# A change to a kernel

A Trainium2 kernel in raw Bass. Each change is traced through the code before it is run; then its result is given, and at the end why.

## The inputs

From the reference program:

~~~python
kernel_name = 'mk_xattn_seq_d4_seqx_r8_3c2079'
~~~

The reference program's inputs, by name, type and shape:

~~~text
x: float32 [8, 128, 256]
ctx_2048: float32 [8, 128, 256]
mask_Bx1xSxS2_ff0: float32 [8, 1, 128, 128]
mask_1x1xSxS2_fc1: float32 [1, 1, 128, 128]
mask_Bx1xSxS2_ff1: float32 [8, 1, 128, 128]
L0_xattn_Wqkv0: float32 [3072, 128]
L0_xattn_Wqkv1: float32 [3072, 128]
L0_xattn_Winj0: float32 [3072, 128]
L0_xattn_Winj1: float32 [3072, 128]
L0_xattn_Wo: float32 [128, 1024]
L0_xattn_bo: float32 [128]
L0_xattn_r_w_bias: float32 [16, 64]
L1_xattn_Wq: float32 [256, 256]
L1_xattn_bq: float32 [256]
L1_xattn_Wk: float32 [256, 64]
L1_xattn_bk: float32 [64]
L1_xattn_Wv: float32 [256, 64]
L1_xattn_bv: float32 [64]
L1_xattn_Wo: float32 [256, 256]
L1_xattn_bo: float32 [256]
L1_xattn_gamma: float32 [256]
L1_xattn_beta: float32 [256]
L2_xattn_ln1_scale: float32 [256]
L2_xattn_ln1_offset: float32 [256]
L2_xattn_wq1: float32 [256, 2048]
L2_xattn_bq1: float32 [2048]
L2_xattn_wk1: float32 [256, 2048]
L2_xattn_bk1: float32 [2048]
L2_xattn_wv1: float32 [256, 2048]
L2_xattn_bv1: float32 [2048]
L2_xattn_wo1: float32 [2048, 256]
L2_xattn_bo1: float32 [256]
L2_xattn_bias_k1: float32 [1, 1, 16, 128]
L2_xattn_bias_v1: float32 [1, 1, 16, 128]
L2_xattn_ln2_scale: float32 [256]
L2_xattn_ln2_offset: float32 [256]
L2_xattn_wq2: float32 [256, 2048]
L2_xattn_bq2: float32 [2048]
L2_xattn_wk2: float32 [256, 2048]
L2_xattn_bk2: float32 [2048]
L2_xattn_wv2: float32 [256, 2048]
L2_xattn_bv2: float32 [2048]
L2_xattn_wo2: float32 [2048, 256]
L2_xattn_bo2: float32 [256]
L2_xattn_bias_k2: float32 [1, 1, 16, 128]
L2_xattn_bias_v2: float32 [1, 1, 16, 128]
L2_xattn_ln_mlp_scale: float32 [256]
L2_xattn_ln_mlp_offset: float32 [256]
L2_xattn_w_fc1: float32 [256, 1024]
L2_xattn_b_fc1: float32 [1024]
L2_xattn_w_fc2: float32 [1024, 256]
L2_xattn_b_fc2: float32 [256]
L3_xattn_ln1_s: float32 [256]
L3_xattn_ln1_b: float32 [256]
L3_xattn_w_qkv: float32 [256, 768]
L3_xattn_b_qkv: float32 [768]
L3_xattn_w_ao: float32 [256, 256]
L3_xattn_b_ao: float32 [256]
L3_xattn_ln2_s: float32 [256]
L3_xattn_ln2_b: float32 [256]
L3_xattn_w_q: float32 [256, 256]
L3_xattn_b_q: float32 [256]
L3_xattn_w_kv: float32 [256, 512]
L3_xattn_b_kv: float32 [512]
L3_xattn_w_co: float32 [256, 256]
L3_xattn_b_co: float32 [256]
L3_xattn_ln3_s: float32 [256]
L3_xattn_ln3_b: float32 [256]
L3_xattn_w1: float32 [256, 1024]
L3_xattn_b1: float32 [1024]
L3_xattn_w2: float32 [1024, 256]
L3_xattn_b2: float32 [256]
~~~

## The kernel

This version passes the check below. Parts that the changes do not touch are left out, as marked.

~~~python
from contextlib import ExitStack
import numpy as np
import concourse.bass as bass
from concourse import mybir
F32 = mybir.dt.float32
F32R = mybir.dt.float32r
ALU = mybir.AluOpType
ACT = mybir.ActivationFunctionType
AX = mybir.AxisListType
P = 128
B = 8
D = 256
KC = D // P
T = B * P
NPAIR = 8
# ... lines 16 to 18 left out
COLS = {}
# ... lines 20 to 28 left out
class Shared:
    def __init__(self, nc, ctx, ins):
        self.nc, self.ctx, self.ins = nc, ctx, ins
        self.shared = {}
        def sb(name, shape, dtype=F32):
            return ctx.enter_context(nc.sbuf_tensor(name, shape, dtype))
        with nc.sbuf_tensor("big", [P, 8192], F32) as big:
            self.big = big
        self.split = sb("split_sources", [P, 2, 2, KC, T], F32R)
        self.wS = sb("split_pair_weights", [P, 2, 3 * KC * D], F32R)
        self.x = sb("x_residual", [P, B, D])
        self.hT = sb("hT", [P, KC, T])
        self.cT = sb("ctxT", [P, KC, T])
        self.qT = sb("qT", [P, 2 * T])
        self.kT = sb("kT", [P, 2 * B * (P + 1)])
# ... lines 44 to 50 left out
        self.wA = sb("weights_a", [P, 2048])
        self.wB = sb("weights_b", [P, 2 * D + 2])
# ... lines 53 to 55 left out
        self.rows = sb("bias_rows", [P, len(ROWS), D])
        self.bv = sb("value_bias_rows", [P, 2, D])
# ... lines 58 to 71 left out
    def row(self, name):
        return self.rows[:, ROWS.index(name), :]
    def col(self, name):
        at, n = COLS[name]
        return self.cols[:, at:at + n]
# ... lines 77 to 85 left out
    def sem(self, name):
        return self.ctx.enter_context(self.nc.semaphore(name))
class Count:
    def __init__(self, sem, base):
        self.sem, self.base = sem, base
def wait(e, count, value):
    if isinstance(count, Count):
        e.wait_ge(count.sem, count.base + value)
    else:
        e.wait_ge(count, value)
class Ring:
    def __init__(self, kinds, depth):
        self.kinds, self.depth = kinds, depth
# ... lines 99 to 106 left out
class Layer0:
    SCALE = 64 ** -0.5
    PACK = 12 * P + 1
    def __init__(self, g):
# ... lines 111 to 113 left out
        self.w_loaded = s("l0_pair_weights_loaded")
        self.wo_loaded = s("l0_wo_loaded")
        self.consts_set = s("l0_key_zeros_set")
        self.s_full = s("l0_s_bank_full")
        self.s_free = s("l0_s_bank_free")
        self.v_full = s("l0_values_in_bank")
        self.v_ready = s("l0_values_ready")
# ... lines 121 to 125 left out
        self.acc_done = s("l0_acc_units_done")
# ... lines 127 to 147 left out
        self.wo = g.wB[:, 0:P]
# ... lines 149 to 151 left out
        self.bo = g.col("l0_bo")
        self.eps = g.eps[:, 0:1]
    def sp(self, e):
        g, ins = self.g, self.g.ins
        e.dma_start(self.z, ins["x_dbl"].rearrange("p (b l) -> p b l", b=B)).then_inc(self.loaded, 16)
        e.dma_start(g.wA[:, 0:self.PACK], ins["l0_w"][0]).then_inc(self.w_loaded, 16)
        e.dma_start(self.u, ins["ctx_dbl"].rearrange("p (b l) -> p b l", b=B)).then_inc(self.loaded, 16)
        e.dma_start(g.consts[:, :], ins["consts"]).then_inc(self.loaded, 16)
        e.dma_start(g.cols[:, :], ins["cols"]).then_inc(self.loaded, 16)
        e.dma_start(self.wo, ins["l0_wo"][0]).then_inc(self.wo_loaded, 16)
        e.dma_start(g.cT[:, :, :], ins["ctxT"]).then_inc(self.loaded, 16)
        e.dma_start(g.rows[:, :, :].rearrange("p r n -> p (r n)"),
                    ins["rows"].broadcast_to([P, len(ROWS) * D])).then_inc(self.loaded, 16)
        def pair(p):
            e.wait_ge(self.v_ready, 8 * p)
            e.wait_ge(self.s_free, 24 * p - 16)
            e.dma_start(g.wA[:, 0:self.PACK], self.at(ins["l0_w"], p)).then_inc(self.w_loaded, 16)
            e.wait_ge(self.acc_done, 8 * p)
            e.dma_start(self.wo, self.at(ins["l0_wo"], p)).then_inc(self.wo_loaded, 16)
        with e.Fori(1, NPAIR) as p:
            pair(p)
    @staticmethod
    def at(array, p):
        return array[bass.ds(p, 1)].rearrange("a p n -> (a p) n")
    def pe(self, e):
# ... lines 177 to 183 left out
        def project_qk(p):
            e.wait_ge(self.w_loaded, 16 * (p + 1))
            n = 0
            for q in range(2):
                for chunk in range(2):
                    for half in range(2):
# ... lines 190 to 194 left out
                        mm.then_inc(self.s_full, 1)
                        n += 1
        def project_v(b, p):
            if b >= 2:
                e.wait_ge(self.v_ready, 8 * p + b - 1)
# ... lines 200 to 206 left out
        def scores(u, it, p):
# ... lines 208 to 210 left out
            e.matmul(bank[it][:, :], self.qT[:, u, it * P:it * P + P],
                     self.kz[:, u, :, :], start=True, stop=True).then_inc(self.s_full, 1)
        def transposes(u, jt, p):
            if jt == 0:
                e.wait_ge(self.norm0, 8 * p + u + 1)
                e.wait_ge(self.norm1, 8 * p + u + 1)
                if u == 0:
                    e.wait_ge(self.v_ready, 8 * p + 7)
# ... lines 219 to 227 left out
        def context(u, h, p):
            if h == 0:
                if u == 0:
                    e.wait_ge(self.v_ready, 8 * p + 8)
# ... lines 232 to 240 left out
        def output(u, p, first):
            e.wait_ge(self.ctx, 8 * p + u + 1)
            if u == 0:
                e.wait_ge(self.wo_loaded, 16 * (p + 1))
            e.matmul(g.acc[u // 2][:, (u % 2) * D:(u % 2) * D + D], self.wo, g.cx[:, u % 2, :],
                     start=first and u % 2 == 0, stop=True, skip_group_check=True)\
                .then_inc(self.acc_done, 1)
# ... lines 248 to 295 left out
    def act(self, e):
        g = self.g
        bank = g.pS
        def evacuate_qk(p):
            n = 0
            for q in range(2):
                for chunk in range(2):
                    for half in range(2):
                        e.wait_ge(self.s_full, 24 * p + n + 1)
# ... lines 305 to 313 left out
        def exps(u, it, p):
            e.wait_ge(self.nmax, 16 * p + 2 * u + it + 1)
            e.wait_ge(self.s_full, 24 * p + 8 + 2 * u + it + 1)
# ... lines 317 to 319 left out
            for h in range(2):
                i = e.activation(self.E[:, u % 4, it, h, :], bank[it][:, h * D:h * D + D], ACT.Exp,
                                 bias=self.st[:, 1, u % 4, it, h:h + 1], scale=self.SCALE,
# ... lines 323 to 355 left out
    def dve(self, e):
        g = self.g
        bank = g.pS
        def maxes(u, it, p):
            e.wait_ge(self.s_full, 24 * p + 8 + 2 * u + it + 1)
# ... lines 361 to 380 left out
        def evacuate_c(u, p):
            e.wait_ge(self.c_full, 8 * p + u + 1)
            if not (isinstance(p, int) and p == 0 and u < 2):
                e.wait_ge(self.acc_done, 8 * p + u - 1)
            e.tensor_copy(g.cx[:, u % 2, :], g.pC[:, 0:D]).then_inc(self.ctx, 1)
        def evacuate_v(b, p):
            e.wait_ge(self.v_full, 8 * p + b + 1)
            e.tensor_copy(g.v[:, b, :], (g.pT, g.pC)[b % 2][:, 0:D]).then_inc(self.v_ready, 1)
# ... lines 389 to 415 left out
        for c in range(4):
            e.wait_ge(self.acc_done, 8 * (NPAIR - 1) + 2 * c + 2)
# ... lines 418 to 433 left out
    def pool(self, e):
        g = self.g
        e.memset(self.kz[64:128, :, 0, :], 0.0).then_inc(self.consts_set, 1)
        e.wait_ge(self.consts_set, 1)
        e.memset(self.kz[0:64, :, 1, :], 0.0).then_inc(self.consts_set, 1)
        e.wait_ge(self.consts_set, 2)
        e.memset(self.eps, 1e-5).then_inc(self.consts_set, 1)
        e.wait_ge(self.consts_set, 3)
        e.memset(g.eps[:, 1:2], -0.5).then_inc(self.consts_set, 1)
        def pair(p):
            for u in range(B):
                e.wait_ge(self.rec, 16 * p + 2 * u + 1)
                e.tensor_tensor(self.E[:, u % 4, 0, :, :], self.E[:, u % 4, 0, :, :],
                                self.st[:, 3, u % 4, 0, :].unsqueeze(2).broadcast_to([P, 2, D]),
                                ALU.mult).then_inc(self.norm0, 1)
        pair(0)
        with e.Fori(1, NPAIR) as p:
            pair(p)
class NormT:
    def __init__(self, g, name, dst, x_ready, prev, norm=None, split=False):
        self.g, self.dst, self.x_ready, self.prev, self.norm = g, dst, x_ready, prev, norm
        self.split = split
        if split:
            (self.hi, self.lo) = g.counts("norm_t_split", high_ready=B, low_ready=B)
        (self.stats, self.aggr, self.veps, self.rstd, self.h, self.t_full, self.done) = g.counts(
            "norm_t" if norm else "plain_t", stats_ready=B, mean_var_ready=B, var_eps_ready=B, rstd_ready=B,
            normalised_ready=B, transposed_in_bank=B, transposed_ready=B)
        self.bn = g.st[:, 64:112].rearrange("p (b k) -> p b k", b=B)
        self.mv = g.st[:, 112:128].rearrange("p (b k) -> p b k", b=B)
        self.ve = g.st[:, 128:136]
        self.rs = g.st[:, 136:144]
        self.banks = [g.pT, g.pC]
    def sp(self, e):
        pass
    def dve(self, e):
# ... lines 469 to 471 left out
        for b in range(B + 3):
# ... lines 473 to 484 left out
            if 1 <= b <= B:
# ... lines 486 to 489 left out
                e.tensor_scalar(g.hn[:, c % 4, :], g.x[:, c, :], self.mv[:, c, 0:1],
                                self.rs[:, c:c + 1], ALU.subtract, ALU.mult).then_inc(self.h.sem, 1)
    def pool(self, e):
        g = self.g
        if not self.norm:
            return
        for b in range(B):
            wait(e, self.aggr, b + 1)
            e.tensor_scalar(self.ve[:, b:b + 1], self.mv[:, b, 1:2], 1e-5, None, ALU.add)\
                .then_inc(self.veps.sem, 1)
            wait(e, self.veps, b + 1)
            e.tensor_tensor(self.rs[:, b:b + 1], self.ve[:, b:b + 1], g.eps[:, 1:2], ALU.pow)\
                .then_inc(self.rstd.sem, 1)
            wait(e, self.rstd, b + 1)
    def pe(self, e):
        g = self.g
        for sem, value in self.prev:
            wait(e, sem, value)
        for b in range(B):
            if self.norm:
                wait(e, self.h, b + 1)
            else:
                wait(e, self.x_ready[0], self.x_ready[1](b))
            if b >= 2:
                wait(e, self.done, b - 1)
            for c in range(KC):
                src = g.hn[:, b % 4, c * P:c * P + P] if self.norm else g.x[:, b, c * P:c * P + P]
                mm = e.transpose(self.banks[b % 2][:, c * P:c * P + P], src, g.ident)
            mm.then_inc(self.t_full.sem, 1)
# ... lines 519 to 537 left out
    def read_x(self):
        return (self.h, B) if self.norm else (self.t_full, B)
    def drained(self):
        return [(self.done, B)] + ([(self.hi, B), (self.lo, B)] if self.split else [])
class SplitContext:
    def __init__(self, g, free):
        self.g, self.free = g, free
        self.hi, self.lo = g.sem("context_high_ready"), g.sem("context_low_ready")
    def sp(self, e):
        pass
    pe = pool = sp
    def act(self, e):
        g = self.g
        for sem, value in self.free:
            wait(e, sem, value)
        for c in range(KC):
            for half in range(2):
                ts = slice(half * HALF, half * HALF + HALF)
                e.activation(g.split[:, 0, 0, c, ts], g.cT[:, c, ts], ACT.Copy).then_inc(self.hi, 1)
    def dve(self, e):
        g = self.g
        for c in range(KC):
            for half in range(2):
                ts = slice(half * HALF, half * HALF + HALF)
                e.wait_ge(self.hi, 2 * c + half + 1)
                e.tensor_tensor(g.split[:, 0, 1, c, ts], g.cT[:, c, ts],
                                g.split[:, 0, 0, c, ts].bitcast(F32), ALU.subtract).then_inc(self.lo, 1)
    def drained(self):
        return [(self.lo, 4)]
class Project:
    def __init__(self, g, name, prev, w_loaded, q_src, kv_src, wq, wk, wv, bq, bk, bv, groups):
        self.g, self.prev, self.w_loaded = g, prev, w_loaded
        self.srcs, self.ws, self.bs = (q_src, kv_src), (wq, wk), (bq, bk)
        self.kv_src, self.wv, self.bv, self.groups = kv_src, wv, bv, groups
        (self.full, self.qk, self.vs, self.ones) = g.counts(
            "project", projection_in_bank=16, q_k_ready=8, v_ready=B, v_ones_set=2)
        self.qT = g.qT[:, :].rearrange("p (m t) -> p m t", m=2)
        self.kT = g.kT[:, 0:2 * T].rearrange("p (m t) -> p m t", m=2)
        self.vx = g.big[:, 4096:8192].rearrange("p (b g n) -> p b g n", b=B, g=4)
        self.banks = g.acc
    def sp(self, e):
        pass
    def pe(self, e):
        for sem, value in self.prev + self.w_loaded:
            wait(e, sem, value)
        n = 0
        for which in range(2):
            for m in range(2):
                for half in range(2):
                    if n >= 4:
                        wait(e, self.qk, n - 3)
# ... lines 589 to 596 left out
        for b in range(B):
            if b < 4:
                wait(e, self.qk, 5 + b)
# ... lines 600 to 605 left out
    def act(self, e):
        n = 0
        for which, dst in enumerate((self.qT, self.kT)):
            for m in range(2):
                for half in range(2):
                    wait(e, self.full, n + 1)
                    e.activation(dst[:, m, half * HALF:half * HALF + HALF], self.banks[n % 4][:, :],
                                 ACT.Identity, bias=self.bs[which][:, m:m + 1]).then_inc(self.qk.sem, 1)
# ... lines 614 to 623 left out
    def pool(self, e):
        for sem, value in self.prev:
            wait(e, sem, value)
        e.memset(self.vx[:, :, 0:self.groups, 64:65], 1.0).then_inc(self.ones.sem, 1)
        wait(e, self.ones, 1)
        e.memset(self.vx[:, :, 0:self.groups, 65:128], 0.0).then_inc(self.ones.sem, 1)
    def drained(self):
        return [(self.qk, 8), (self.vs, B), (self.ones, 2)]
class SmallHeads:
    def __init__(self, g, name, prev, hd, scale, multiply, masks_ready):
        self.g, self.prev, self.hd, self.scale, self.multiply = g, prev, hd, scale, multiply
# ... lines 635 to 649 left out
        self.kT = g.kT[:, 0:2 * T].rearrange("p (m t) -> p m t", m=2)
# ... lines 651 to 660 left out
    def sp(self, e):
        pass
# ... lines 663 to 665 left out
    def pool(self, e):
        for sem, value in self.prev + self.masks_ready:
            wait(e, sem, value)
        for n in range(self.N + 1):
            if n < self.N:
                b, _, m, h = self.unit(n)
                if n >= 3:
                    wait(e, self.s_full, n - 2)
                e.tensor_tensor(self.km[:, n % 3], self.kT[:, m, b * P:b * P + P].unsqueeze(1)
                                .broadcast_to([P, 4, P]),
                                self.heads[:, h:h + 4].unsqueeze(2).broadcast_to([P, 4, P]),
                                ALU.mult).then_inc(self.keys.sem, 1)
            if self.multiply and n >= 1:
                k = n - 1
                b = self.unit(k)[0]
                wait(e, self.scaled, k + 1)
                e.tensor_tensor(self.sm[:, k % 4], self.sm[:, k % 4], self.amask(b), ALU.subtract)\
                    .then_inc(self.masked.sem, 1)
# ... lines 684 to 689 left out
    def pe(self, e):
        g = self.g
        for sem, value in self.prev:
            wait(e, sem, value)
        for s in range(self.N + 4):
            if s < self.N:
# ... lines 696 to 700 left out
                e.matmul(self.bS[n % 2][:, :], self.qT[:, m, b * P:b * P + P], self.km[:, n % 3],
                         start=True, stop=True).then_inc(self.s_full.sem, 1)
# ... lines 703 to 721 left out
    def act(self, e):
        for s in range(self.N + 2):
# ... lines 724 to 729 left out
            if n < self.N:
# ... lines 731 to 733 left out
                for j in range(4):
                    i = e.activation(self.E[:, n % 4, j, :], self.sm[:, n % 4, j, :], ACT.Exp,
                                     bias=self.mn[:, n % 4, j:j + 1], scale=-1.0)
                i.then_inc(self.exp.sem, 1)
    def dve(self, e):
        g, hd = self.g, self.hd
        for sem, value in self.masks_ready:
            wait(e, sem, value)
        for s in range(self.N + 5):
            n = s
            if n < self.N:
                b = self.unit(n)[0]
                wait(e, self.s_full, n + 1)
# ... lines 747 to 759 left out
            if n >= 0:
# ... lines 761 to 767 left out
                step, first = (P, hd * gr) if hd == 8 else (P + hd, 0)
# ... lines 769 to 773 left out
    def drained(self):
        return [(self.done, self.N), (self.pt, self.N)]
class OutProject:
    def __init__(self, g, name, prev, heads, wo, bo, x_read, w_loaded):
        self.g, self.prev, self.heads, self.wo, self.bo = g, prev, heads, wo, bo
        self.x_read, self.w_loaded = x_read, w_loaded
        (self.xb, self.t_full, self.cx, self.o_full, self.x) = g.counts(
            "out_project", x_plus_bias_ready=B, transposed_in_bank=B, contextT_ready=B,
            output_in_bank=B, x_ready=B)
        self.bT = [g.acc[2], g.acc[3]]
        self.bO = [g.pS[0], g.pS[1]]
    def sp(self, e):
        pass
    def pool(self, e):
        pass
    def add_bias(self, e):
        wait(e, *self.x_read)
# ... lines 791 to 793 left out
    def pe(self, e):
        g = self.g
        for sem, value in self.prev + self.w_loaded:
            wait(e, sem, value)
        for s in range(B + 1):
            if s < B:
                b = s
                if b >= 2:
                    wait(e, self.cx, b - 1)
                for c in range(KC):
                    mm = e.transpose(self.bT[b % 2][:, c * P:c * P + P], g.v[:, b, c * P:c * P + P],
                                     g.ident)
                mm.then_inc(self.t_full.sem, 1)
            b = s - 1
            if b >= 0:
                wait(e, self.cx, b + 1)
                if b >= 2:
                    wait(e, self.x, b - 1)
                for c in range(KC):
                    mm = e.matmul(self.bO[b % 2][:, 0:D], g.cx[:, b % 2, c * P:c * P + P],
                                  self.wo[:, c, :], start=c == 0, stop=c == KC - 1)
                mm.then_inc(self.o_full.sem, 1)
# ... lines 816 to 829 left out
    def drained(self):
        return [(self.x, B), (self.cx, B)]
class NormRows:
    def __init__(self, g, name, x_ready, eps, gamma, beta):
        self.g, self.x_ready, self.eps, self.gamma, self.beta = g, x_ready, eps, gamma, beta
        (self.stats, self.aggr, self.veps, self.rstd, self.h, self.scaled, self.x) = g.counts(
            "norm_rows", stats_ready=B, mean_var_ready=B, var_eps_ready=B, rstd_ready=B,
            normalised_ready=B, scaled_ready=B, x_ready=B)
        self.bn = g.st[:, 64:112].rearrange("p (b k) -> p b k", b=B)
        self.mv = g.st[:, 112:128].rearrange("p (b k) -> p b k", b=B)
        self.ve = g.st[:, 128:136]
        self.rs = g.st[:, 136:144]
    def sp(self, e):
        pass
    pe = act = sp
    def dve(self, e):
        g = self.g
        for b in range(B + 1):
# ... lines 848 to 852 left out
            if b >= 1:
                c = b - 1
                wait(e, self.rstd, c + 1)
                e.tensor_scalar(g.x[:, c, :], g.x[:, c, :], self.mv[:, c, 0:1],
                                self.rs[:, c:c + 1], ALU.subtract, ALU.mult).then_inc(self.h.sem, 1)
    def pool(self, e):
        g = self.g
        for b in range(B):
            wait(e, self.aggr, b + 1)
            e.tensor_scalar(self.ve[:, b:b + 1], self.mv[:, b, 1:2], self.eps, None, ALU.add)\
                .then_inc(self.veps.sem, 1)
            wait(e, self.veps, b + 1)
            e.tensor_tensor(self.rs[:, b:b + 1], self.ve[:, b:b + 1], g.eps[:, 1:2], ALU.pow)\
                .then_inc(self.rstd.sem, 1)
            wait(e, self.h, b + 1)
            e.tensor_tensor(g.x[:, b, :], g.x[:, b, :], self.gamma, ALU.mult).then_inc(self.scaled.sem, 1)
            wait(e, self.scaled, b + 1)
            e.tensor_tensor(g.x[:, b, :], g.x[:, b, :], self.beta, ALU.add).then_inc(self.x.sem, 1)
            wait(e, self.x, b + 1)
class Mlp:
    def __init__(self, g, name, prev, func, b1, b2, x_read, ins_names, w_free):
        self.g, self.prev, self.func, self.b1, self.b2, self.x_read = g, prev, func, b1, b2, x_read
        self.ins_names, self.w_free = ins_names, w_free
        (self.w_loaded, self.xb, self.f_full, self.gelu, self.o_full, self.x) = g.counts(
            "mlp", weights_loaded=32, x_plus_bias_ready=B, hidden_in_bank=16,
            gelu_ready=16, output_in_bank=B, x_ready=B)
        self.gT = g.big[:, :].rearrange("p (f t) -> p f t", f=8)
        self.bO = [g.pS[0], g.pS[1], g.pT, g.pC]
    def sp(self, e):
        pass
    def load(self, e):
        g = self.g
        for sem, value in self.w_free:
            wait(e, sem, value)
        e.dma_start(g.w1[:, :, :], g.ins[self.ins_names[0]]).then_inc(self.w_loaded.sem, 16)
        e.dma_start(g.w2[:, :, :], g.ins[self.ins_names[1]]).then_inc(self.w_loaded.sem, 16)
    def pool(self, e):
        wait(e, *self.x_read)
        for b in range(B):
            e.tensor_tensor(self.g.x[:, b, :], self.g.x[:, b, :], self.b2, ALU.add)\
                .then_inc(self.xb.sem, 1)
    def pe(self, e):
        g = self.g
        for sem, value in self.prev:
            wait(e, sem, value)
        wait(e, self.w_loaded, 32)
        n = 0
        for half in range(2):
            for f in range(8):
                if n >= 4:
                    wait(e, self.gelu, n - 3)
                for c in range(KC):
                    mm = e.matmul(g.acc[n % 4][:, :], g.w1[:, c, f * P:f * P + P],
                                  g.hT[:, c, half * HALF:half * HALF + HALF],
                                  start=c == 0, stop=c == KC - 1)
# ... lines 908 to 917 left out
    def act(self, e):
        n = 0
        for half in range(2):
            for f in range(8):
                wait(e, self.f_full, n + 1)
                e.activation(self.gT[:, f, half * HALF:half * HALF + HALF], self.g.acc[n % 4][:, :],
                             self.func, bias=self.b1[:, f:f + 1]).then_inc(self.gelu.sem, 1)
                n += 1
    def dve(self, e):
        g = self.g
        for b in range(B):
            wait(e, self.xb, b + 1)
            wait(e, self.o_full, b + 1)
            e.tensor_tensor(g.x[:, b, :], self.bO[b % 4][:, 0:D], g.x[:, b, :], ALU.add)\
                .then_inc(self.x.sem, 1)
    def drained(self):
        return [(self.x, B), (self.gelu, 16)]
PARTS = [(c, left, right) for c in range(KC) for left, right in ((0, 0), (0, 1), (1, 0))]
# ... lines 936 to 944 stand in the diff
         self.w_hi, self.w_lo) = g.counts(
            "cross", pair_weights_loaded=16 * NPAIR, value_rows_loaded=16 * NPAIR,
            wo_loaded=16 * NPAIR, value_bias_ready=NPAIR, learnt_key_ready=2 * NPAIR,
            x_plus_bias_ready=B, s_bank_full=16 * NPAIR, s_bank_free_by_act=16 * NPAIR, values_in_bank=8 * NPAIR,
            values_ready=8 * NPAIR, t_bank_full=8 * NPAIR, probsT_ready=8 * NPAIR,
            c_bank_full=8 * NPAIR, ctx_ready=8 * NPAIR, acc_units_done=8 * NPAIR,
            max_ready=8 * NPAIR, negmax_ready=8 * NPAIR, recip_ready=8 * NPAIR,
            probs_normalised=8 * NPAIR, x_ready=B, weights_high_ready=NPAIR,
            weights_low_ready=2 * NPAIR)
        self.w = g.wS[:, :, :].rearrange("p k (q c n) -> p k q c n", q=3, c=KC)
        self.bias = g.wA[:, 3 * KC * D:self.PACK]
        self.wo = g.wB[:, 0:2 * D].rearrange("p (h n) -> p h n", h=2)
        self.bias_v = g.wB[:, 2 * D:2 * D + 2]
        self.qT = g.qT[:, :].rearrange("p (h t) -> p h t", h=2)
        self.kT = g.kT[:, :].rearrange("p (h b t) -> p h b t", h=2, b=B)
        self.E = g.E[:, :, 0:2 * (P + 1)].rearrange("p n (h t) -> p n h t", h=2)
        self.PT = g.PT[:, :, 0:D].rearrange("p n (h t) -> p n h t", h=2)
# ... lines 962 to 983 stand in the diff
        def claim(n, p):
            need = self.ring.before(n, p)
            if need is not None:
                wait(e, self.s_free, need[1])
        def project_qk(p):
            wait(e, self.w_lo, 2 * p + 1)
            n = 0
            for q in range(2):
                for h in range(2):
                    for half in range(2):
                        claim(n, p)
                        for i, (c, kw, ks) in enumerate(PARTS):
                            mm = e.matmul(bank[n % 2][:, :], self.w[:, kw, q, c, h * P:h * P + P],
                                          g.split[:, 1 - q, ks, c, half * HALF:half * HALF + HALF],
                                          start=i == 0, stop=i == len(PARTS) - 1)
                        mm.then_inc(self.s_full.sem, 1)
                        n += 1
        def project_v(b, p):
            if b >= 2:
                wait(e, self.v_ready, 8 * p + b - 1)
            elif not (isinstance(p, int) and p == 0):
                wait(e, (self.pt, self.ctx)[b], 8 * p)
            if b == 0:
                wait(e, self.w_lo, 2 * p + 2)
            for i, (c, kw, ks) in enumerate(PARTS):
                mm = e.matmul((g.pT, g.pC)[b % 2][:, 0:D], g.split[:, 0, ks, c, b * P:b * P + P],
                              self.w[:, kw, 2, c, :], start=i == 0, stop=i == len(PARTS) - 1)
            mm.then_inc(self.v_full.sem, 1)
        def scores(u, p):
            claim(8 + u, p)
            if u == 0:
                wait(e, self.s_free, 16 * p + 8)
                wait(e, self.bk, 2 * p + 2)
            for h in range(2):
                mm = e.matmul(bank[u % 2][:, h * (P + 1):(h + 1) * (P + 1)],
                              self.qT[:, h, u * P:u * P + P], self.kT[:, h, u, :],
                              start=True, stop=True)
            mm.then_inc(self.s_full.sem, 1)
        def transposes(u, p):
            wait(e, self.norm, 8 * p + u + 1)
            if u == 0:
                wait(e, self.v_ready, 8 * p + 7)
            if not (isinstance(p, int) and p == 0 and u == 0):
# ... lines 1027 to 1030 left out
        def context(u, p):
            wait(e, self.pt, 8 * p + u + 1)
            if u == 0:
                wait(e, self.v_ready, 8 * p + 8)
            if not (isinstance(p, int) and p == 0 and u == 0):
# ... lines 1036 to 1040 left out
        def output(u, p, first):
            wait(e, self.ctx, 8 * p + u + 1)
            if u == 0:
                wait(e, self.wo_loaded, 16 * (p + 1))
            for h in range(2):
                mm = e.matmul(g.acc[u // 2][:, (u % 2) * D:(u % 2) * D + D],
                              g.cx[:, u % 2, h * P:h * P + P], self.wo[:, h, :],
                              start=first and h == 0 and u % 2 == 0, stop=True,
                              skip_group_check=True)
            mm.then_inc(self.acc_done.sem, 1)
        def steps(slots, p, first):
            for s in slots:
# ... lines 1053 to 1061 left out
                if 0 <= s - 4 < B:
                    output(s - 4, p, first)
        for sem, value in self.prev:
            wait(e, sem, value)
# ... lines 1066 to 1069 left out
        def pair(p, first):
            steps(range(B, B + 1), p - 1, first)
            project_qk(p)
            steps(range(B + 1, B + 4), p - 1, first)
# ... lines 1074 to 1080 left out
    def act(self, e):
        g = self.g
        bank = g.pS
        def evacuate_qk(p):
            n = 0
            for q in range(2):
                for h in range(2):
                    for half in range(2):
                        wait(e, self.s_full, 16 * p + n + 1)
                        bias = self.bias[:, 2 * q + h:2 * q + h + 1]
                        if q == 0:
                            i = e.activation(self.qT[:, h, half * HALF:half * HALF + HALF],
                                             bank[n % 2][:, :], ACT.Identity, bias=bias)
                        else:
                            i = e.activation(self.kT[:, h, 4 * half:4 * half + 4, 0:P],
                                             bank[n % 2][:, :].rearrange("p (b t) -> p b t", b=4),
                                             ACT.Identity, bias=bias)
                        i.then_inc(self.s_free.sem, 1)
                        n += 1
        def exps(u, p):
            wait(e, self.nmax, 8 * p + u + 1)
            if not isinstance(p, int) or p > 0 or u >= 4:
                wait(e, self.t_full, 8 * p + u - 3)
                wait(e, self.norm, 8 * p + u - 3)
            for h in range(2):
                i = e.activation(self.E[:, u % 4, h, :], bank[u % 2][:, h * (P + 1):(h + 1) * (P + 1)],
                                 ACT.Exp, bias=self.st[:, 1, u % 4, h:h + 1], scale=self.SCALE,
# ... lines 1108 to 1127 left out
    def dve(self, e):
        g = self.g
        bank = g.pS
        bias_v = self.bias_v.unsqueeze(2).broadcast_to([P, 2, P])
        def evacuate_v(b, p):
            if b == 0:
                wait(e, self.bvx, p + 1)
                wait(e, self.bk, 2 * p + 2)
            wait(e, self.v_full, 8 * p + b + 1)
            e.tensor_tensor(g.v[:, b, :], (g.pT, g.pC)[b % 2][:, 0:D], g.bv[:, 0, :], ALU.add)\
                .then_inc(self.v_ready.sem, 1)
        def maxes(u, p):
            wait(e, self.s_full, 16 * p + 8 + u + 1)
# ... lines 1141 to 1145 left out
        def normalise(u, p):
# ... lines 1147 to 1149 left out
            e.tensor_tensor(self.E[:, u % 4, :, 0:P], self.E[:, u % 4, :, 0:P],
                            self.st[:, 3, u % 4, :].unsqueeze(2).broadcast_to([P, 2, P]),
                            ALU.mult).then_inc(self.norm.sem, 1)
        def evacuate_c(u, p):
            wait(e, self.c_full, 8 * p + u + 1)
            if u == 0:
                wait(e, self.wo_loaded, 16 * (p + 1))
            if not (isinstance(p, int) and p == 0 and u < 2):
                wait(e, self.acc_done, 8 * p + u - 1)
# ... lines 1159 to 1171 left out
                if 0 <= s - 3 < B:
                    evacuate_c(s - 3, p)
        def pair(p):
            for b in range(4):
                evacuate_v(b, p)
            steps(range(B), p)
        pair(0)
        with e.Fori(1, NPAIR) as p:
            steps(range(B, B + 4), p - 1)
            pair(p)
        steps(range(B, B + 4), NPAIR - 1)
        for b in range(B):
            wait(e, self.xb, b + 1)
            wait(e, self.acc_done, 8 * (NPAIR - 1) + 2 * (b // 2) + 2)
            e.tensor_tensor(g.x[:, b, :], g.acc[b // 2][:, (b % 2) * D:(b % 2) * D + D],
# ... lines 1187 to 1218 stand in the diff
    done = g.sem("stored")
    for b in range(B):
        wait(e, ready, base[b])
        e.dma_start(g.out[b], g.x[:, b, :]).then_inc(done, 16)
    e.wait_ge(done, 16 * B)
def build_program(nc, ins, out, stop=None):
    with ExitStack() as ctx:
        g = Shared(nc, ctx, ins)
        g.out = out
        stages, last = plan(g, stop)
        block = ctx.enter_context(nc.Block())
        @block.sync
        def _(e):
            for s in stages:
                s.sp(e)
            store(g, e, *last)
        @block.tensor
        def _(e):
            for s in stages:
                s.pe(e)
        @block.scalar
        def _(e):
            for s in stages:
                s.act(e)
        @block.vector
        def _(e):
            for s in stages:
                s.dve(e)
        @block.gpsimd
        def _(e):
            for s in stages:
                s.pool(e)
class Loads:
    def __init__(self, g, name, loads, free=()):
        self.g, self.loads, self.free = g, loads, free
        self.sem = g.sem(f"{name}_loaded")
    def sp(self, e):
        for sem, value in self.free:
            wait(e, sem, value)
        for dst, src in self.loads:
            e.dma_start(dst, src).then_inc(self.sem, 16)
    def pe(self, e):
        pass
# ... lines 1262 to 1264 left out
class AdditiveMask:
    def __init__(self, g, name, loaded, free):
        self.g, self.loaded, self.free = g, loaded, free
        self.sem = g.sem(f"{name}_amask_ready")
    def pool(self, e):
        for sem, value in self.loaded + self.free:
            wait(e, sem, value)
        e.tensor_scalar(self.g.amask[:, :, :], self.g.mask[:, :, :], -1.0, 10000.0, ALU.add, ALU.mult)\
            .then_inc(self.sem, 1)
    def pe(self, e):
        pass
    act = dve = sp = pe
    def done(self):
        return [(self.sem, 1)]
def plan(g, stop):
    ins, col, row = g.ins, g.col, g.row
    by_batch = lambda sem: (sem, lambda b: b + 1)
    w1 = g.w1[:, :, :].rearrange("p c n -> p (c n)")
    l1_loads = Loads(g, "l1", [(w1[:, 0:1792], ins["l1_w"]), (g.mask[:, :, :], ins["mask0"])])
    l0 = Layer0(g)
    stages = [l1_loads, l0]
    x_l0 = (l0.x_done, lambda b: 2 * (b // 2) + 2)
    l0_end = [(l0.x_done, 8), (l0.f_sd, 4)]
    if stop and stop[0] == "0":
        return stages, (x_l0[0], [x_l0[1](b) for b in range(B)])
    wq, wk = (w1[:, i:i + 512].rearrange("p (c n) -> p c n", c=KC) for i in (0, 512))
    wv = w1[:, 1024:1280].rearrange("p (c n) -> p c n", c=KC)
    wo = w1[:, 1280:1792].rearrange("p (c n) -> p c n", c=KC)
    t1 = NormT(g, "transpose_l1", g.hT, x_l0, l0_end)
    p1 = Project(g, "l1_p", t1.drained(), l1_loads.done(), g.hT, g.cT, wq, wk, wv, col("l1_bq"),
                 col("l1_bk"), row("l1_bv"), 1)
    a1 = SmallHeads(g, "l1_a", p1.drained(), 8, 8 ** -0.5, False, l1_loads.done())
# ... lines 1297 to 1319 stand in the diff
    wc = g.wC[:, :]
    s_loads = Loads(g, "l3_self", [(wa, ins["l3_self"])], [(a3.acc_done, 64)])
    c_loads = Loads(g, "l3_cross", [(wc, ins["l3_cross"])])
    am1 = AdditiveMask(g, "l3_self", masks.done(), [])
    three = lambda w, n: w[:, 0:KC * n].rearrange("p (c n) -> p c n", c=KC)
    wqkv, wao = three(wa, 3 * D), wa[:, 1536:2048].rearrange("p (c n) -> p c n", c=KC)
    wq3, wkv3 = three(wc, D), wc[:, 512:1536].rearrange("p (c n) -> p c n", c=KC)
    wco = wc[:, 1536:2048].rearrange("p (c n) -> p c n", c=KC)
    t5 = NormT(g, "l3_t1", g.hT, by_batch(m2.x), m2.drained(), (col("l3_ln1_s"), col("l3_ln1_b")))
    p5 = Project(g, "l3_p1", t5.drained(), s_loads.done(), g.hT, g.hT, wqkv[:, :, 0:D],
                 wqkv[:, :, D:2 * D], wqkv[:, :, 2 * D:3 * D], col("l3_bq"), col("l3_bk"),
                 row("l3_bv"), 4)
    a5 = SmallHeads(g, "l3_a1", p5.drained(), 16, 0.25, True, masks.done() + am1.done())
    a5.one_mask = True
    o5 = OutProject(g, "l3_o1", a5.drained(), 16, wao, row("l3_b_ao"), t5.read_x(), [])
    masks2 = Loads(g, "l3_masks2", [(g.mask[:, :, :], ins["mask2"])], a5.drained())
    am2 = AdditiveMask(g, "l3_cross", masks2.done(), a5.drained())
    t6 = NormT(g, "l3_t2", g.hT, by_batch(o5.x), o5.drained(), (col("l3_ln2_s"), col("l3_ln2_b")))
    p6 = Project(g, "l3_p2", t6.drained(), c_loads.done(), g.hT, g.cT, wq3, wkv3[:, :, 0:D],
                 wkv3[:, :, D:2 * D], col("l3_bq2"), col("l3_bk2"), row("l3_bv2"), 4)
    a6 = SmallHeads(g, "l3_a2", p6.drained(), 16, 0.25, True, masks2.done() + am2.done())
    o6 = OutProject(g, "l3_o2", a6.drained(), 16, wco, row("l3_b_co"), t6.read_x(), [])
    t7 = NormT(g, "l3_t3", g.hT, by_batch(o6.x), o6.drained(), (col("l3_ln3_s"), col("l3_ln3_b")))
    m3 = Mlp(g, "l3_m", t7.drained(), ACT.Gelu_apprx_tanh, col("l3_b1"), row("l3_b2"), t7.read_x(),
             ("l3_w1", "l3_w2"), [(m2.x, B)])
    stages += [s_loads, c_loads, MlpLoads(m3), am1, t5, p5, BiasAhead(o5), a5, o5, masks2, am2, t6, p6,
               BiasAhead(o6), a6, o6, t7, m3]
    return stages, (m3.x, list(range(1, B + 1)))
class BiasAhead:
    def __init__(self, stage):
        self.stage = stage
    def pool(self, e):
        self.stage.add_bias(e)
# ... lines 1353 to 1358 stand in the diff
    def sp(self, e):
        self.mlp.load(e)
    def pe(self, e):
        pass
    act = dve = pool = pe
def layout(a):
    f = {k: np.asarray(v) for k, v in a.items()}
    c = np.ascontiguousarray
    out = {}
    out["x_dbl"] = c(f["x"].transpose(1, 0, 2).reshape(P, B * D))
    out["ctx_dbl"] = c(f["ctx_2048"].transpose(1, 0, 2).reshape(P, B * D))
    out["ctxT"] = c(f["ctx_2048"].reshape(T, KC, P).transpose(2, 1, 0))
    w = np.stack([f["L0_xattn_Wqkv0"], f["L0_xattn_Winj0"], f["L0_xattn_Wqkv1"], f["L0_xattn_Winj1"]])
    w = w.reshape(4, 3, NPAIR, P, P).transpose(2, 4, 1, 0, 3).reshape(NPAIR, P, 12 * P)
    rwb = f["L0_xattn_r_w_bias"].reshape(NPAIR, P, 1)
# ... lines 1374 to 1377 left out
    wk = np.broadcast_to(f["L1_xattn_Wk"].reshape(D, 8, 1, 8), (D, 8, 4, 8)).reshape(D, D)
    bk = np.broadcast_to(f["L1_xattn_bk"].reshape(8, 1, 8), (8, 4, 8)).reshape(D)
# ... lines 1380 to 1382 left out
    w, wo, rows = [], [], []
    for i in "12":
        n = lambda name: f[f"L2_xattn_{name}{i}"]
        m = np.stack([n("wq"), n("wk"), n("wv")]).reshape(3, KC, P, NPAIR, D)
        m = m.transpose(3, 2, 0, 1, 4).reshape(NPAIR, P, 3 * KC * D)
        bias = np.stack([n(k).reshape(NPAIR, 2, P) for k in ("bq", "bk", "bias_k")])
        w.append(np.concatenate([m, bias.transpose(1, 3, 0, 2).reshape(NPAIR, P, 6)], axis=2))
        m = n("wo").reshape(NPAIR, 2, P, D).transpose(0, 2, 1, 3).reshape(NPAIR, P, 2 * D)
        wo.append(np.concatenate([m, n("bias_v").reshape(NPAIR, 2, P).transpose(0, 2, 1)], axis=2))
        rows.append(np.stack([n("bv").reshape(NPAIR, D), n("bias_v").reshape(NPAIR, D)], axis=1)
                    .reshape(NPAIR, 2 * D))
    for i in range(2):
        out[f"l2_w_{i}"], out[f"l2_wo_{i}"], out[f"l2_bv_{i}"] = c(w[i]), c(wo[i]), c(rows[i])
# ... lines 1396 to 1405 left out
    rows = {"l1_bv": np.concatenate([f["L1_xattn_bv"], np.zeros(D - 64, np.float32)]),
            "l3_bv": b_qkv[2 * D:], "l3_bv2": b_kv[D:]}
    cols = {"l1_bk": bk, "l3_bq": b_qkv[0:D], "l3_bk": b_qkv[D:2 * D], "l3_bq2": f["L3_xattn_b_q"],
            "l3_bk2": b_kv[0:D]}
    named = lambda name: f[name[0:2].upper() + "_xattn" + name[2:]]
    out["rows"] = c(np.concatenate([rows[n] if n in rows else named(n) for n in ROWS]).reshape(1, -1))
    out["cols"] = c(np.concatenate([(cols[n] if n in cols else named(n)).reshape(-1, P).T
                                    for n in COLS], axis=1))
    row = np.arange(P)[:, None]
    out["consts"] = np.concatenate([
        np.eye(P, dtype=np.float32), np.full((P, P), 1.0 / P, np.float32),
        (row // 8 == np.arange(16)[None, :]).astype(np.float32),
        (row // 16 == np.arange(8)[None, :]).astype(np.float32)], axis=1)
    return out
def kernel(**inputs):
# ... lines 1421 to 1424 left out
    ins = {k: nc.dram_tensor("in_" + k, a.shape, F32, kind="ExternalInput").ap() for k, a in arrays.items()}
    out = nc.dram_tensor("out", (B, P, D), F32, kind="ExternalOutput").ap()
    build_program(nc, ins, out)
    r = run_bass_kernel_spmd(nc, [{"in_" + k: a for k, a in arrays.items()}], core_ids=[0])
    return r.results[0]["out"]
~~~

## The check

Each version is built for the chip and then run in the instruction-level simulator with its race detector on. The run must end, and the outputs must be finite and agree with the reference within bounds. A version can fail by a data race, a semaphore race, a deadlock, NaN or inf, wrong values, a read of memory that it has not written, or a refusal by the build. The simulator fills memory that was never written with NaN and refuses most reads of bytes that still belong to an earlier tile.

## Change 1, to the kernel above

~~~diff
--- before.py
+++ after.py
@@ -936,9 +936,9 @@
 class CrossAttention:
     SCALE = 128 ** -0.5
     PACK = 3 * KC * D + 6
-    def __init__(self, g, name, layer, prev, x_read, bo, w_free):
+    def __init__(self, g, name, layer, prev, x_read, bo, w_free, wo_free):
         self.g, self.layer, self.prev, self.x_read, self.bo = g, layer, prev, x_read, bo
-        self.w_free = w_free
+        self.w_free, self.wo_free = w_free, wo_free
         (self.w_loaded, self.bv_loaded, self.wo_loaded, self.bvx, self.bk, self.xb,
          self.s_full, self.s_free, self.v_full, self.v_ready, self.t_full, self.pt, self.c_full,
          self.ctx, self.acc_done, self.max, self.nmax, self.rec, self.norm, self.x,
@@ -962,22 +962,30 @@
         self.st = g.st[:, 192:224].rearrange("p (k n h) -> p k n h", k=4, n=4)
         self.ring = Ring(["act"] * 16, 2)
     def sp(self, e):
-        g, ins, at = self.g, self.g.ins, Layer0.at
-        w, rows, wo = (ins[f"{k}{self.layer}"] for k in ("l2_w_", "l2_bv_", "l2_wo_"))
-        def first(a):
-            return a[0:1].rearrange("a p n -> (a p) n")
-        for sem, value in self.w_free:
-            wait(e, sem, value)
-        bv = g.bv[:, :, :].rearrange("p k n -> p (k n)")
-        e.dma_start(g.wA[:, 0:self.PACK], first(w)).then_inc(self.w_loaded.sem, 16)
-        e.dma_start(bv, rows[0:1].broadcast_to([P, 2 * D])).then_inc(self.bv_loaded.sem, 16)
-        e.dma_start(g.wB[:, :], first(wo)).then_inc(self.wo_loaded.sem, 16)
+        at = Layer0.at
+        w, rows, wo = self.sources()
         with e.Fori(1, NPAIR) as p:
             wait(e, self.v_ready, 8 * p)
-            e.dma_start(g.wA[:, 0:self.PACK], at(w, p)).then_inc(self.w_loaded.sem, 16)
-            e.dma_start(bv, rows[bass.ds(p, 1)].broadcast_to([P, 2 * D])).then_inc(self.bv_loaded.sem, 16)
+            self.load_w(e, at(w, p), rows[bass.ds(p, 1)])
             wait(e, self.acc_done, 8 * p)
-            e.dma_start(g.wB[:, :], at(wo, p)).then_inc(self.wo_loaded.sem, 16)
+            self.load_wo(e, at(wo, p))
+    def sources(self):
+        return (self.g.ins[f"{k}{self.layer}"] for k in ("l2_w_", "l2_bv_", "l2_wo_"))
+    def load_first(self, e):
+        w, rows, wo = self.sources()
+        for sem, value in self.w_free:
+            wait(e, sem, value)
+        self.load_w(e, w[0:1].rearrange("a p n -> (a p) n"), rows[0:1])
+        for sem, value in self.wo_free:
+            wait(e, sem, value)
+        self.load_wo(e, wo[0:1].rearrange("a p n -> (a p) n"))
+    def load_w(self, e, w, rows):
+        g = self.g
+        e.dma_start(g.wA[:, 0:self.PACK], w).then_inc(self.w_loaded.sem, 16)
+        e.dma_start(g.bv[:, :, :].rearrange("p k n -> p (k n)"), rows.broadcast_to([P, 2 * D]))\
+            .then_inc(self.bv_loaded.sem, 16)
+    def load_wo(self, e, wo):
+        e.dma_start(self.g.wB[:, :], wo).then_inc(self.wo_loaded.sem, 16)
     def pe(self, e):
         g = self.g
         bank = g.pS
@@ -1187,32 +1195,34 @@
                             g.x[:, b, :], ALU.add).then_inc(self.x.sem, 1)
     def pool(self, e):
         g = self.g
-        def prepare(p):
-            wait(e, self.w_loaded, 16 * (p + 1))
-            wait(e, self.bv_loaded, 16 * (p + 1))
-            e.tensor_tensor(g.bv[:, 0, :], g.bv[:, 0, :], g.bv[:, 1, :], ALU.subtract)\
-                .then_inc(self.bvx.sem, 1)
-            n = 3 * KC * D
-            e.tensor_copy(g.wS[:, 0, :], g.wA[:, 0:n]).then_inc(self.w_hi.sem, 1)
-            wait(e, self.w_hi, p + 1)
-            qk = 2 * KC * D
-            e.tensor_tensor(g.wS[:, 1, 0:qk], g.wA[:, 0:qk], g.wS[:, 0, 0:qk].bitcast(F32),
-                            ALU.subtract).then_inc(self.w_lo.sem, 1)
-            if not (isinstance(p, int) and p == 0):
-                wait(e, self.s_full, 16 * p)
-            e.tensor_tensor(g.wS[:, 1, qk:n], g.wA[:, qk:n], g.wS[:, 0, qk:n].bitcast(F32),
-                            ALU.subtract).then_inc(self.w_lo.sem, 1)
-            for h in range(2):
-                e.tensor_copy(self.kT[:, h, :, P], self.bias[:, 4 + h:5 + h].broadcast_to([P, B]))\
-                    .then_inc(self.bk.sem, 1)
         for sem, value in self.prev:
             wait(e, sem, value)
-        prepare(0)
+        self.learnt_keys(e)
         wait(e, *self.x_read)
         for b in range(B):
             e.tensor_tensor(g.x[:, b, :], g.x[:, b, :], self.bo, ALU.add).then_inc(self.xb.sem, 1)
         with e.Fori(1, NPAIR) as p:
-            prepare(p)
+            self.prepare(e, p)
+            self.learnt_keys(e)
+    def prepare(self, e, p):
+        g = self.g
+        wait(e, self.w_loaded, 16 * (p + 1))
+        wait(e, self.bv_loaded, 16 * (p + 1))
+        e.tensor_tensor(g.bv[:, 0, :], g.bv[:, 0, :], g.bv[:, 1, :], ALU.subtract)\
+            .then_inc(self.bvx.sem, 1)
+        n, qk = 3 * KC * D, 2 * KC * D
+        e.tensor_copy(g.wS[:, 0, :], g.wA[:, 0:n]).then_inc(self.w_hi.sem, 1)
+        wait(e, self.w_hi, p + 1)
+        e.tensor_tensor(g.wS[:, 1, 0:qk], g.wA[:, 0:qk], g.wS[:, 0, 0:qk].bitcast(F32),
+                        ALU.subtract).then_inc(self.w_lo.sem, 1)
+        if not (isinstance(p, int) and p == 0):
+            wait(e, self.s_full, 16 * p)
+        e.tensor_tensor(g.wS[:, 1, qk:n], g.wA[:, qk:n], g.wS[:, 0, qk:n].bitcast(F32),
+                        ALU.subtract).then_inc(self.w_lo.sem, 1)
+    def learnt_keys(self, e):
+        for h in range(2):
+            e.tensor_copy(self.kT[:, h, :, P], self.bias[:, 4 + h:5 + h].broadcast_to([P, B]))\
+                .then_inc(self.bk.sem, 1)
     def drained(self):
         return [(self.x, B)]
 def store(g, e, ready, base):
@@ -1297,23 +1307,23 @@
     o1 = OutProject(g, "l1_o", a1.drained(), 8, wo, row("l1_bo"), t1.read_x(), [])
     n1 = NormRows(g, "l1_n", by_batch(o1.x), 1e-6, row("l1_gamma"), row("l1_beta"))
     split = SplitContext(g, [(l0.acc_done, 64), (l0.f_x, 4)])
-    stages += [t1, split, p1, BiasAhead(o1), a1, o1, n1]
+    t2 = NormT(g, "l2_t1", g.hT, by_batch(n1.x), o1.drained(), (col("l2_ln1_scale"), col("l2_ln1_offset")),
+               True)
+    a2 = CrossAttention(g, "l2_a1", 0, t2.drained() + split.drained(), t2.read_x(), row("l2_bo1"),
+                        [(l0.acc_done, 64)], [])
+    stages += [t1, split, FirstPair(a2), p1, BiasAhead(o1), a1, o1, n1]
     if stop and stop[0] == "1":
         return stages, (n1.x, list(range(1, B + 1)))
     masks = Loads(g, "l3_masks", [(g.mask[:, 0, :], ins["mask1"])], a1.drained())
-    t2 = NormT(g, "l2_t1", g.hT, by_batch(n1.x), o1.drained(), (col("l2_ln1_scale"), col("l2_ln1_offset")),
-               True)
-    a2 = CrossAttention(g, "l2_a1", 0, t2.drained() + split.drained(), t2.read_x(), row("l2_bo1"),
-                        [(l0.acc_done, 64)])
     t3 = NormT(g, "l2_t2", g.hT, by_batch(a2.x), a2.drained(), (col("l2_ln2_scale"), col("l2_ln2_offset")),
                True)
     a3 = CrossAttention(g, "l2_a2", 1, t3.drained(), t3.read_x(), row("l2_bo2"),
-                        [(a2.acc_done, 64)])
+                        [(a2.v_ready, 64)], [(a2.acc_done, 64)])
     t4 = NormT(g, "l2_t3", g.hT, by_batch(a3.x), a3.drained(),
                (col("l2_ln_mlp_scale"), col("l2_ln_mlp_offset")))
     m2 = Mlp(g, "l2_m", t4.drained(), ACT.Gelu, col("l2_b_fc1"), row("l2_b_fc2"), t4.read_x(),
              ("l2_w1", "l2_w2"), o1.drained())
-    stages += [masks, t2, MlpLoads(m2), a2, t3, a3, t4, m2]
+    stages += [masks, t2, MlpLoads(m2), a2, FirstPair(a3), t3, a3, t4, m2]
     if stop and stop[0] == "2":
         return stages, (m2.x, list(range(1, B + 1)))
     wa = g.wA[:, :]
@@ -1353,6 +1363,16 @@
     def pe(self, e):
         pass
     act = dve = sp = pe
+class FirstPair:
+    def __init__(self, stage):
+        self.stage = stage
+    def sp(self, e):
+        self.stage.load_first(e)
+    def pool(self, e):
+        self.stage.prepare(e, 0)
+    def pe(self, e):
+        pass
+    act = dve = pe
 class MlpLoads:
     def __init__(self, mlp):
         self.mlp = mlp
~~~

### Trace

1. The hunks in order.
   - `__init__`: adds `wo_free`.
   - `sp`: the first loads (`wA[:, 0:PACK]`, `bv`, `wB`) move to `load_first`, split into `load_w` and `load_wo`. The loop calls the same helpers.
   - `pool`: `prepare` becomes a method without its two `kT` copies. These become `learnt_keys`, called after the `prev` waits and in the loop after `prepare`. The buffers they write are `wS`, `bv`, `kT`.
   - `plan`: `t2` and `a2` are built earlier. `FirstPair(a2)` goes between `split` and `p1`, `FirstPair(a3)` between `a2` and `t3`. `a3` now frees on `a2.v_ready` 64 for `wA`/`bv` and `a2.acc_done` 64 for `wB`.
   - New class `FirstPair`: `sp` and `pool` only.

2. Names and shapes. `sources()` is a generator of three items, unpacked as three. `w[0:1].rearrange("a p n -> (a p) n")` gives [128, 1542], and PACK = 3*2*256 + 6 = 1542. `rows[0:1]` is [1, 512], broadcast to [128, 512] = `bv` flattened. `wB` is [128, 514]. `self.bias` is set in `__init__` before `learnt_keys` uses it. The Pool operands are all SBUF, as in the old body. Nothing new is allocated.

3. Do the earlier constructions shift counter bases? `Count` carries a `base`, and `wait` uses `count.base + value`. `t1` has no norm and uses "plain_t"; `t2` is still the first "norm_t" user, before `t3`. `a2` is still the first "cross" user, before `a3`. So if the left-out `counts` accumulates by name, the order within each name is unchanged: `a2.w_loaded` starts at 0 and `a3.w_loaded` at 16*8 = 128.

4. `FirstPair(a2)` on SP. After the Layer0 loop it waits `l0.acc_done` 64, then issues three DMAs. Layer0's last output matmul (u=7, p=7) raises acc_done to 64. Its lhs is `self.wo` = `wB[:, 0:128]`, so the `wB` reads are over, matmuls completing in program order. The pair-7 projections from `wA` feed scores and values that feed this output, so those reads are over as well. `bv` has no printed Layer0 user.

5. What lies between the new and the old point? Formerly `masks.sp` (waiting `a1.drained()`) and `MlpLoads.sp` (waiting `o1.drained()`) stood ahead on SP, and these incidental guards are now gone. Do layer 1 stages use `wA`, `wB`, `bv` or `wS`? `p1` and `o1` take weights from `w1` slices 0:1792. `vx` is `big[:, 4096:8192]`; keys and queries sit in `kT` and `qT`. `t1` reads `g.x` and writes `hT`. `o1` uses `cx`, `v` and the acc and pS banks. The definitions of `km` and `sm` in `SmallHeads` are left out, and so are Layer0's scratch views. No printed line puts either on the four buffers.

6. `big` is released straight after allocation and `split`, of equal size (8192 four-byte elements), follows. They can share bytes, but `wS` is allocated after `split` with its own lifetime, so a `big` write does not reach `wS` if the allocator places in order. The change adds no write to `big` or `split`.

7. `FirstPair(a2)` on Pool. `prepare(0)` waits `w_loaded` 16 and `bv_loaded` 16, subtracts in `bv`, writes `wS[:, 0]`, waits `w_hi` 1, then writes both parts of `wS[:, 1]`. The wait covers the cross-core rule for consecutive Pool instructions. The high part is read after that wait. PE first reads `wS` in a2's `project_qk(0)`, behind `w_lo` 1, and in `project_v(0, 0)`, behind `w_lo` 2. DVE reads `bv` behind `bvx` 1.

8. Could Pool now block? `p1.pool` memsets and `BiasAhead(o1)` queue behind `prepare(0)`, which needs DMAs that need only `l0.acc_done` 64. Layer0's Pool work precedes it in program order, and SP has already issued the l1 loads. No cycle arises.

9. `kT` columns. Why were the copies split off? a2's `kT[:, h, :, 128]` shares `g.kT` with layer 1's `kT[:, 0:2048]`, which p1 writes and a1 reads. `learnt_keys` stays after a2's `prev` (`t2.drained()`), and t2 waits on `o1.drained()`, beyond a1's key reads. A hoist of these too would have collided; this closes on `for sem, value in self.prev: wait(e, sem, value)` standing before `self.learnt_keys(e)`. The bias columns of `wA` were seen by Pool in step 7, and load p=1 waits `v_ready` 8, behind `evacuate_v(0, 0)` with its `wait(e, self.bk, 2 * p + 2)`.

10. Loop trips. p=1: Pool `prepare(1)` waits `w_loaded` 32, `s_full` 16, then `learnt_keys`. `s_full` 16 means pair 0's scores have read the old learnt columns, and this wait still precedes the copies. p=4: 80 and 64. p=7: 128 and 112. Copies total 16, equal to `learnt_key_ready=2 * NPAIR`. `bvx` totals 8, `w_lo` 16.

11. `FirstPair(a3)` on SP. It follows a2's loop, whose last trip waited `acc_done` 56. It waits `a2.v_ready` 64 and overwrites `wA` and `bv`. Is a2's pair 7 finished with them? `evacuate_v(0, 7)` waits `bk` 16, raised after `prepare(7)` and both copies, so Pool is finished if the copies complete. Values 1..7 follow on DVE, the last `bv` read being the one that gives 64. ACT's `self.bias` reads are the open case: `evacuate_qk` raises `s_free` to 16*7 + 8, and `scores(0)` waits for it.

12. Does `v_ready` 64 follow `scores(0, 7)`? DVE issues `evacuate_v` for b = 0..3, then `steps(range(B))`, where the remaining values must be placed; that body is left out. If values 4..7 sit behind `maxes(0)`, which waits `s_full` 16p + 9, the chain closes. The loop reloads the same `wA` bytes on `wait(e, self.v_ready, 8 * p)` after that identical body in `pair(p)`, with the same ACT readers. Pair 7 runs that same body, so the ordering a2 has at 8, 16, ..., 56 is exactly the one at 64.

13. `prepare(0)` of a3 on Pool writes `wS` and `bv` once `w_loaded` is at 128 + 16, hence after `v_ready` 64. All pair-7 `project_v` matmuls have then been evacuated, and the `project_qk` matmuls fed the scores of step 12. The p=0 form skips the `s_full` wait. That wait matters for `kT`, and a3's copies come only after `t3.drained()`, which follows `a2.x`.

14. Shared DMA counts. a2's last `w_loaded` and `bv_loaded` reach 128 before `bvx` 8, hence before `v_ready` 64 and a3's loads, so no a3 increment can fill an a2 wait. The Trainium skill's DMA page warns of two DMAs in flight on one semaphore; here the earlier has landed. `wo_loaded` likewise: `load_wo` waits `acc_done` 64, and `output(0, 7)` waited for 128. DVE's `bias_v` reads precede ctx 64, hence acc_done 64.

15. Can the early a3 stage deadlock? a2's final outputs need neither SP nor Pool after a2's loops, and `xb` is incremented before Pool's loop. t3's Pool work waits only behind `prepare(0)`, which needs `v_ready` 64. No cycle.

16. Weighing. No fault is found. The riskiest access is a3's early DMA into `wA` while pair 7 still runs; it closes on `[(a2.v_ready, 64)]`, the loop's own reload condition, with `wB` held back by `wo_free`. The residue is a left-out view in Layer0 or SmallHeads on `wS` or `wA`, which would be a data race at `FirstPair(a2)`. The forecast is a pass.

Verdict before the run: it passes the check (chance of passing: 84 in 100).

### Result

The version passed the check.

## Why change 1 passed

A near version deadlocked:

~~~text
DeadlockException: Deadlock detected!
simulate(): machine quiescent with 49 timeline(s) still parked — deadlock:
  core 0 I-10426: parked on SemWait { wait: SyncWait { sync_type: semaphore, id: 174, ant_name: Some("cross_pair_weights_loaded"), wait_mode: sem_ge_imm, wait_value: Some(16), wait_reg: None }, receive_overhead_ns: 8 }
  core 0 I-1169: parked on SemWait { wait: SyncWait { sync_type: semaphore, id: 138, ant_name: Some("project_v_ready"), wait_mode: sem_ge_imm, wait_value: Some(1), wait_reg: None }, receive_overhead_ns: 29 }
[cut]
~~~

From that version to this one:

~~~diff
--- before.py
+++ after.py
@@ -963,22 +963,28 @@
         self.ring = Ring(["act"] * 16, 2)
     def sp(self, e):
-        g, ins, at = self.g, self.g.ins, Layer0.at
-        w, rows, wo = (ins[f"{k}{self.layer}"] for k in ("l2_w_", "l2_bv_", "l2_wo_"))
-        def first(a):
-            return a[0:1].rearrange("a p n -> (a p) n")
-        for sem, value in self.w_free:
-            wait(e, sem, value)
-        bv = g.bv[:, :, :].rearrange("p k n -> p (k n)")
-        e.dma_start(g.wA[:, 0:self.PACK], first(w)).then_inc(self.w_loaded.sem, 16)
-        e.dma_start(bv, rows[0:1].broadcast_to([P, 2 * D])).then_inc(self.bv_loaded.sem, 16)
-        for sem, value in self.wo_free:
-            wait(e, sem, value)
-        e.dma_start(g.wB[:, :], first(wo)).then_inc(self.wo_loaded.sem, 16)
+        at = Layer0.at
+        w, rows, wo = self.sources()
         with e.Fori(1, NPAIR) as p:
             wait(e, self.v_ready, 8 * p)
-            e.dma_start(g.wA[:, 0:self.PACK], at(w, p)).then_inc(self.w_loaded.sem, 16)
-            e.dma_start(bv, rows[bass.ds(p, 1)].broadcast_to([P, 2 * D])).then_inc(self.bv_loaded.sem, 16)
+            self.load_w(e, at(w, p), rows[bass.ds(p, 1)])
             wait(e, self.acc_done, 8 * p)
-            e.dma_start(g.wB[:, :], at(wo, p)).then_inc(self.wo_loaded.sem, 16)
+            self.load_wo(e, at(wo, p))
+    def sources(self):
+        return (self.g.ins[f"{k}{self.layer}"] for k in ("l2_w_", "l2_bv_", "l2_wo_"))
+    def load_first(self, e):
+        w, rows, wo = self.sources()
+        for sem, value in self.w_free:
+            wait(e, sem, value)
+        self.load_w(e, w[0:1].rearrange("a p n -> (a p) n"), rows[0:1])
+        for sem, value in self.wo_free:
+            wait(e, sem, value)
+        self.load_wo(e, wo[0:1].rearrange("a p n -> (a p) n"))
+    def load_w(self, e, w, rows):
+        g = self.g
+        e.dma_start(g.wA[:, 0:self.PACK], w).then_inc(self.w_loaded.sem, 16)
+        e.dma_start(g.bv[:, :, :].rearrange("p k n -> p (k n)"), rows.broadcast_to([P, 2 * D]))\
+            .then_inc(self.bv_loaded.sem, 16)
+    def load_wo(self, e, wo):
+        e.dma_start(self.g.wB[:, :], wo).then_inc(self.wo_loaded.sem, 16)
     def pe(self, e):
         g = self.g
@@ -1361,9 +1367,11 @@
     def __init__(self, stage):
         self.stage = stage
+    def sp(self, e):
+        self.stage.load_first(e)
     def pool(self, e):
         self.stage.prepare(e, 0)
     def pe(self, e):
         pass
-    act = dve = sp = pe
+    act = dve = pe
 class MlpLoads:
     def __init__(self, mlp):
~~~

The move could most easily have broken where Pool's `prepare(0)` was hoisted ahead of `p1`. It begins with `wait(e, self.w_loaded, 16 * (p + 1))`, so SP must issue that load before any wait of its own on work that Pool has queued behind `prepare(0)`. `FirstPair.sp` does so: `self.stage.load_first(e)` stands at the same place in `stages`, behind only `w_free`, here `l0.acc_done` 64.

The near version hoisted only the Pool half; its `sp` was `pass` and the first loads stayed in `CrossAttention.sp`. On SP that lies behind `masks`, which waits `a1.drained()`, and `MlpLoads(m2)`, which waits `o1.drained()`. Pool parked on "cross_pair_weights_loaded" at 16, so its later `p1.pool` memsets and `a1.pool` key products never ran. `a1` could not drain, SP could not pass `masks`, and the load was never issued. The message names the wait for 16; the rest of the cycle is read from the code. The second parked wait, "project_v_ready" at 1, fits layer 1 being stuck; its instruction is not identified.

The deciding rule comes from the code: each engine's instructions run in stage order, so a hoisted wait needs its producer hoisted too where the producer stands behind work queued after that wait. On the chip a cyclic wait would also hang (not run).

The trace in hindsight. The forecast was right. Step 8 decided it: `prepare(0)` needs DMAs "that need only `l0.acc_done` 64". Step 5 named the guards ahead on SP, `masks.sp` and `MlpLoads.sp`, that make the near version a cycle. Step 12 rested on the left-out DVE `steps` body and argued from the loop's equal reload condition; steps 3 and 5 rested on left-out `counts` and scratch views. The pass settles these doubts for the simulator's race detector.

To carry over. When a prefetch and its consumer are hoisted to an earlier stage, check on every engine that the producer is issued before any wait which depends on work queued behind the consumer.
